# A change to a kernel

A Trainium2 kernel in raw Bass. Each change is traced through the code before it is run; then its result is given, and at the end why.

## The inputs

From the reference program:

~~~python
kernel_name = 'mk_seq_preln_d1_jaxref_r8_dc0886'
_drawn_inputs = setup_inputs
def setup_inputs(seed: int=0):
    np.random.seed(seed)
    _w = jnp.asarray
    def _L0_attn_setup():
        import jax, jax.numpy as jnp
        import numpy as np
        B, L, D = (2, 256, 128)
        H, HD = (16, 64)
        LD = 32
        key = jax.random.key(seed)
        ks = jax.random.split(key, 6)
        s = lambda fan_in: 1.0 / np.sqrt(fan_in)
        x_bld = jax.random.normal(ks[0], (B, L, D), dtype=jnp.float32)
        Wq = jax.random.normal(ks[1], (D, H, HD), dtype=jnp.float32) * s(D)
        Wkv_down = jax.random.normal(ks[2], (D, LD), dtype=jnp.float32) * s(D)
        Wk_up = jax.random.normal(ks[3], (LD, H, HD), dtype=jnp.float32) * s(LD)
        Wv_up = jax.random.normal(ks[4], (LD, H, HD), dtype=jnp.float32) * s(LD)
        Wout = jax.random.normal(ks[5], (H, HD, D), dtype=jnp.float32) * s(H * HD)
        return {'x_bld': x_bld, 'Wq': Wq, 'Wkv_down': Wkv_down, 'Wk_up': Wk_up, 'Wv_up': Wv_up, 'Wout': Wout}
    _L0_attn_in = _L0_attn_setup()
    def _L0_ffn_setup():
        import jax, jax.numpy as jnp
        import numpy as np
        TEMPERATURE = 0.5
        CAPACITY_FACTOR = 1.25
        TOP_K = 1
        key = jax.random.key(seed)
        ks = jax.random.split(key, 5)
        B, S, D, H, E = (4, 256, 128, 256, 8)
        s = 0.02
        return {'x': jax.random.normal(ks[0], (B, S, D), jnp.float32), 'gate_w': jax.random.normal(ks[1], (E, D), jnp.float32) * s, 'gate_b': jnp.zeros((E,), jnp.float32), 'rms_w': jnp.ones((E,), jnp.float32), 'w1': jax.random.normal(ks[2], (E, D, H), jnp.float32) * s, 'b1': jnp.zeros((E, H), jnp.float32), 'w2': jax.random.normal(ks[3], (E, H, D), jnp.float32) * s, 'b2': jnp.zeros((E, D), jnp.float32)}
    _L0_ffn_in = _L0_ffn_setup()
    _d = {'L0_attn_x_bld': _L0_attn_in['x_bld'], 'L0_attn_Wq': _L0_attn_in['Wq'], 'L0_attn_Wkv_down': _L0_attn_in['Wkv_down'], 'L0_attn_Wk_up': _L0_attn_in['Wk_up'], 'L0_attn_Wv_up': _L0_attn_in['Wv_up'], 'L0_attn_Wout': _L0_attn_in['Wout'], 'L0_ffn_gate_w': _L0_ffn_in['gate_w'], 'L0_ffn_gate_b': _L0_ffn_in['gate_b'], 'L0_ffn_rms_w': _L0_ffn_in['rms_w'], 'L0_ffn_w1': _L0_ffn_in['w1'], 'L0_ffn_b1': _L0_ffn_in['b1'], 'L0_ffn_w2': _L0_ffn_in['w2'], 'L0_ffn_b2': _L0_ffn_in['b2']}
    _x0 = _d['L0_attn_x_bld']
    _d['L0_attn_x_bld'] = jax.random.normal(jax.random.fold_in(jax.random.key(seed), 1), (32, 256, 128), dtype=_x0.dtype)
    del _x0
    return _d
def setup_inputs(seed=0):
    import zlib
    import numpy as np
    out = dict(_drawn_inputs(seed))
    spreads = {'L0_ffn_gate_b': (0.0, 0.1),
     'L0_ffn_rms_w': (1.0, 0.2),
     'L0_ffn_b1': (0.0, 0.1),
     'L0_ffn_b2': (0.0, 0.1)}
    factors = {}
    for name, (base, spread) in spreads.items():
        noise = np.random.default_rng([zlib.crc32(name.encode()), seed]).standard_normal(out[name].shape)
        drawn = base * np.exp(spread * noise) if base else spread * noise
        out[name] = jnp.asarray(drawn.astype(out[name].dtype))
    for name, factor in factors.items():
        out[name] = (out[name] * factor).astype(out[name].dtype)
    return out
~~~

## The kernel

This version passes the check below. Parts that the changes do not touch are left out, as marked.

~~~python
import concourse.bass as bass
from concourse import mybir
from contextlib import ExitStack
def preln_block(nc, x, Wq, Wkv, Wk_up, Wv_up, Wout, gate_w, gate_b, rms_w, w1, b1, w2, b2, out):
    F32, F32R, BF16 = mybir.dt.float32, mybir.dt.float32r, mybir.dt.bfloat16
    ALU, ACT, AX = mybir.AluOpType, mybir.ActivationFunctionType, mybir.AxisListType
    B, L, D = x.shape
    _, H, HD = Wq.shape
    C = Wkv.shape[1]
    E, _, FH = w1.shape
    P = 128
    G = P // C
    NG = H // G
    QT = L // P
    NT = B * QT
    NBUF = 3
    PR = 6
    HC = E * FH // P
# ... lines 19 to 25 left out
    KS = 3 * C
# ... lines 27 to 31 left out
    with keep:
        def sem(name):
            return keep.enter_context(nc.semaphore(name))
        def sb(name, shape, dt=F32):
            return keep.enter_context(nc.sbuf_tensor(name, shape, dt))
# ... lines 37 to 41 left out
        ident = sb("ident", [P, P])
        neg_ident = sb("neg_ident", [P, P], F32R)
        w1_raw = sb("w1_raw", [P, E, FH])
        w2_raw = sb("w2_raw", [P, HC, D])
        banks = [keep.enter_context(nc.psum_tensor(f"bank{i}", [P, 512], F32)) for i in range(2)]
        SA = keep.enter_context(nc.psum_tensor("scores_q", [P, 3, 512], F32))
        SB_ = keep.enter_context(nc.psum_tensor("scores_k", [P, 3, 512], F32))
        Qs = [sb(f"Qstack{i}", [P, H, L], F32R) for i in range(NBUF)]
        Ls = [sb(f"Lstack{i}", [P, L], F32R) for i in range(NBUF)]
        Ln = [sb(f"latent{i}", [P, QT, C], F32) for i in range(NBUF)]
        Pr = [sb(f"probs{i}", [P, PG + G * P], F32) for i in range(PR)]
        xn = sb("xn", [P, QT, D], F32)
        xnT = sb("xnT", [P, L], F32)
        xT_hi = sb("xT_hi", [P, L], F32R)
        xT_lo = sb("xT_lo", [P, L], F32R)
        q_hi = sb("q_hi", [P, NG, L], F32R)
        q_lo = sb("q_lo", [P, NG, L], F32R)
        qmax = sb("qmax", [P, H, QT], F32)
        m_hi = sb("m_hi", [H * QT, P], F32R)
        m_lo = sb("m_lo", [H * QT, P], F32R)
# ... lines 62 to 66 left out
        wk_sb = Pr[1][0:C, 0:H * HD]
        wv_sb = Pr[2][0:C, 0:H * HD]
        wo_sb = Pr[3][:, 0:H * HD].rearrange("p (g o) -> p g o", o=D)
        wqT = Pr[4][:, 0:H * HD].rearrange("p (g d) -> p g d", d=D)
# ... lines 71 to 77 stand in the diff
        mask = sb("mask", [P, L])
        one_t = sb("one_t", [P, NG, C], F32)
        neg_half = sb("neg_half", [P, SQ], F32)
        x_in = [sem(f"x_in{i}") for i in range(5)]
        wq_in, wk_in, wo_in, lat_in, ffn_in = sem("wq_in"), sem("wk_in"), sem("wo_in"), sem("lat_in"), sem("ffn_in")
        consts, zeroed = sem("consts"), sem("zeroed")
        ones_set, selects_begun = sem("ones_set"), sem("selects_begun")
        k_zeroed, wT_ready, wT_copied, v_copied = sem("k_zeroed"), sem("wT_ready"), sem("wT_copied"), sem("v_copied")
        A_ready, A_copied, vo_ready, vo_copied = sem("A_ready"), sem("A_copied"), sem("vo_ready"), sem("vo_copied")
        var_ready, rstd_done = sem("var_ready"), sem("rstd_done")
        maxima_begun = sem("maxima_begun")
        stats_done, aggr_done = sem("stats_done"), sem("aggr_done")
# ... lines 90 to 95 stand in the diff
        m_stacked = [sem(f"m_stacked{i}") for i in range(NBUF)]
        scores_ready, max_done = sem("scores_ready"), sem("max_done")
        mT_ready, mhi_done, m_done = sem("mT_ready"), sem("mhi_done"), sem("m_done")
        scoresT_ready, exp_done, masked, summed = sem("scoresT_ready"), sem("exp_done"), sem("masked"), sem("summed")
        o_ready, o_copied, d_ready, rden_done = sem("o_ready"), sem("o_copied"), sem("d_ready"), sem("rden_done")
        on_done, out_ready, x1_done, stats2_done = sem("on_done"), sem("out_ready"), sem("x1_done"), sem("stats2_done")
# ... lines 102 to 109 left out
        def columns(t, k):
            return t[:, 2 * k:2 * k + 2, :].rearrange("p a q -> p (a q)")
# ... lines 112 to 115 left out
        def later(b, k):
            return not isinstance(b, int) or b >= k
        def turn(r, u, k):
            return r + (u + k) // NBUF, (u + k) % NBUF
# ... lines 120 to 129 left out
        b1_rows = sb("b1_rows", [HC, P], F32)
        b1_col = sb("b1_col", [P, HC], F32)
        gw = sb("gw", [E, D], F32)
        gw_parts = sb("gw_parts", [P, 2, E], F32R)
        gate_rows = sb("gate_rows", [1, 2, E], F32)
        b2_rows = sb("b2_rows", [E, D], F32)
        ones = sb("ones", [E, P], F32)
        gate_bc = sb("gate_bc", [P, 2, E], F32)
        zero_col, gelu_of_zero = sb("zero_col", [P, 1]), sb("gelu_of_zero", [P, 1])
        b2_col = sb("b2_col", [D, 1], F32)
# ... lines 140 to 149 left out
        z = sb("z", [P, CT, E], F32)
        ez = sb("ez", [P, CT, E], F32)
        zmax = sb("zmax", [P, CT], F32)
# ... lines 153 to 159 stand in the diff
        b1_in, gw_in, b2_in = sem("b1_in"), sem("gw_in"), sem("b2_in")
        small_ready, gwh_done, small_done, w_hi_done, w_lo_done = [sem(n_) for n_ in
            ("small_ready", "gwh_done", "small_done", "w_hi_done", "w_lo_done")]
        st2 = sb("st2", [P, CT, 6], F32)
        st2_done, aggrs_begun = sem("st2_done"), sem("aggrs_begun")
        fv = sem("fv")
        var_done, rstd2_done, xn2_done, xT2_ready, xhi_done, xlo_done = [sem(n_) for n_ in
            ("var_done", "rstd2_done", "xn2_done", "xT2_ready", "xhi_done", "xlo_done")]
        lg_ready, ms_done, rms_done, z_done, ez_done, norm_done = [sem(n_) for n_ in
            ("lg_ready", "ms_done", "rms_done", "z_done", "ez_done", "norm_done")]
        up_ready, hhi_done, hid_done, hlo_done, down_done = [sem(n_) for n_ in
# ... lines 171 to 181 left out
        def after(c, k):
            return not isinstance(c, int) or c >= k
        with nc.Block() as block:
            @block.sync
            def _(sp):
                sp.dma_start(X[:, 0:FIRST, :], x_tiles[:, 0:FIRST, :]).then_inc(x_in[0], 16)
                sp.dma_start(wq_sb, Wq.rearrange("d h k -> d (h k)")).then_inc(wq_in, 16)
                sp.dma_start(wk_sb, Wk_up.rearrange("c h k -> c (h k)")).then_inc(wk_in, 16)
                sp.dma_start(wv_sb, Wv_up.rearrange("c h k -> c (h k)")).then_inc(wk_in, 16)
                sp.dma_start(X[:, FIRST:SQ, :], x_tiles[:, FIRST:SQ, :]).then_inc(x_in[1], 16)
                sp.dma_start(wo_sb, Wout.rearrange("(g a) k o -> (a k) g o", a=2)).then_inc(wo_in, 16)
                for n in range(1, 4):
                    sp.dma_start(X[:, SQ * n:SQ * n + SQ, :], x_tiles[:, SQ * n:SQ * n + SQ, :]).then_inc(x_in[n + 1], 16)
                sp.dma_start(w1_raw[:, :, :], w1.rearrange("e d f -> d e f")).then_inc(ffn_in, 16)
                sp.dma_start(w2_raw[:, :, :], w2.rearrange("e (a p) d -> p (e a) d", p=P)).then_inc(ffn_in, 16)
                sp.dma_start(gw[:, :], gate_w).then_inc(gw_in, 16)
                sp.dma_start(gate_rows[:, 0, :], gate_b.rearrange("(o e) -> o e", o=1)).then_inc(gw_in, 16)
                sp.dma_start(gate_rows[:, 1, :], rms_w.rearrange("(o e) -> o e", o=1)).then_inc(gw_in, 16)
# ... lines 200 to 221 stand in the diff
                    sp.wait_ge(y_done, c + 1)
                    sp.dma_start(out_tiles[:, bass.ds(c * CT, CT), :], y[u][:, :, :]).then_inc(stored[u], 16)
                chunks(sp, chunk_step)
                for u in range(2):
                    sp.wait_ge(stored[u], 16 * (NC // 2))
            @block.gpsimd
            def _(pool):
                pool.memset(ident[:, :], 0.0).then_inc(zeroed, 1)
# ... lines 230 to 249 left out
                def low_xT(b):
                    pool.wait_ge(xT_copied, b + 1)
                    pool.tensor_tensor(xT_lo[:, :], xnT[:, :], xT_hi[:, :].bitcast(F32), ALU.subtract).then_inc(xT_lo_done, 1)
# ... lines 253 to 256 left out
                def mask_probs(b, t, u):
                    pool.wait_ge(exp_done, NG * b + t + 1)
                    pool.sem_inc(selects_begun, 1)
                    blocks = Pr[(NG * u + t) % PR][:, :].rearrange("p (n q) -> p n q", q=P)
                    for part in (blocks[:, 0:2 * G:2, :], blocks[:, 2 * G:3 * G, :]):
                        ins = pool.affine_select(out=part, in_=part, compare_op=ALU.is_ge, fill=0.0, base=0,
                                                 pattern=[[0, G], [1, P]], channel_multiplier=-1)
                    ins.then_inc(masked, 1)
# ... lines 265 to 269 left out
                def divide(b):
# ... lines 271 to 274 left out
                    pool.tensor_tensor(On[:, :, :], O[:, :, :], rdb[:, :, :], ALU.mult).then_inc(on_done, 1)
# ... lines 276 to 278 left out
                def gates(c):
                    pool.wait_ge(ms_done, c + 1)
                    pool.tensor_tensor(rms[:, :], ms[:, :], neg_half[:, 0:CT], ALU.pow).then_inc(rms_done, 1)
                    pool.wait_ge(z_done, c + 1)
                    pool.tensor_tensor(ez[:, :, :].rearrange("p j e -> p (j e)"), euler[:, :],
                                       z[:, :, :].rearrange("p j e -> p (j e)"), ALU.pow).then_inc(ez_done, 1)
# ... lines 285 to 297 stand in the diff
                    mask_probs(i, 3, u)
                    if isinstance(i, int) and i in (1, 2):
                        root(SQ * (i + 1), SQ, 4 * i + 3)
                batches(pool, step)
                divide(B - 1)
# ... lines 303 to 309 left out
            def _(act):
# ... lines 311 to 315 left out
                for s in range(2):
                    half = slice(HD * s, HD * s + HD)
                    act.activation(wkT[half, :, s, :], SB_[half, 2, 0:H // 2 * C].rearrange("p (g c) -> p g c", c=C),
                                   ACT.Copy).then_inc(wT_copied, 1)
                act.activation(wvT, SB_[:, 2, H // 2 * C:H * C].rearrange("p (g c) -> p g c", c=C), ACT.Copy).then_inc(v_copied, 1)
                def copy_A():
                    act.wait_ge(A_ready, 1)
                    act.activation(A_hi[:, :, :].rearrange("p h c -> p (h c)"), SA[:, 0, :], ACT.Copy, scale=float(HD) ** -0.5)
                    act.activation(A_full, SA[:, 0, :], ACT.Copy, scale=float(HD) ** -0.5).then_inc(A_copied, 1)
                def copy_vo():
                    act.wait_ge(vo_ready, 1)
                    for s in range(2):
                        ins = act.activation(Wvo[:, s::2, :], SB_[:, s, 0:NG // 2 * D].rearrange("p (t o) -> p t o", o=D), ACT.Copy)
# ... lines 329 to 354 stand in the diff
                        act.wait_ge(on_done, b)
                    act.activation(O[:, t, :], banks[int(t != 1)][:, 0:L], ACT.Copy).then_inc(o_copied, 1)
                def exps(b, t, u):
                    act.wait_ge(scoresT_ready, NG * b + t + 1)
                    if t >= 2 and later(b, 1):
                        act.wait_ge(d_ready, b)
                    if t < 2 and later(b, 2):
                        act.wait_ge(d_ready, b - 1)
                    bank = score_banks(b, t)
# ... lines 364 to 405 stand in the diff
                        if more and k == 10:
                            high_x(c + 1, 1 - u)
                        act.wait_ge(up_ready, HC * c + k + 1)
                        if k >= NH or after(c, 1):
                            act.wait_ge(down_done, HC * c + k + 1 - NH)
                        act.activation(h_hi[k % NH][:, :], up_banks[k % RU], ACT.Gelu,
                                       bias=b1_col[:, k:k + 1]).then_inc(hhi_done, 1)
                        act.activation(hid[k % NH][:, :], up_banks[k % RU], ACT.Gelu,
                                       bias=b1_col[:, k:k + 1]).then_inc(hid_done, 1)
                chunks(act, chunk_step)
            @block.vector
            def _(dve):
                dve.memset(wkT, 0.0).then_inc(k_zeroed, 1)
# ... lines 419 to 424 stand in the diff
                        ins = dve.bn_stats(stats[:, k, :], X[:, k, :])
                    ins.then_inc(stats_done, 1)
# ... lines 427 to 431 left out
                    dve.tensor_scalar(std[:, first:first + n], mv[:, first:first + n, 1], EPS, None,
                                      ALU.add).then_inc(var_ready, 1)
                def normalize(b):
                    if later(b, 1):
                        dve.wait_ge(xT_ready, b)
                    for s in range(QT):
                        n = bass.ds(b * QT + s, 1)
                        ins = dve.tensor_scalar(xn[:, s, :], X[:, n, :].rearrange("p o d -> p (o d)"),
# ... lines 440 to 454 stand in the diff
                            if a_ == 0:
                                part, late = bank[:, 0, j * P:j * P + P], mask[:, P:L]
                            else:
                                part, late = bank[:, a_, j % 2 * L:j % 2 * L + L], mask[:, :]
                            ins = dve.tensor_tensor_reduce(part, part, late, 1.0, MASKED, ALU.add, ALU.max,
                                                           qmax[:, G * t + j, min(a_, 1):min(a_, 1) + 1])
                        ins.then_inc(max_done, 1)
                def split_max(b, r, u):
                    dve.wait_ge(mT_ready, b + 1)
                    if later(b, 1):
                        rr, uu = turn(r, u, -1)
                        dve.wait_ge(m_stacked[uu], 32 * (rr + 1))
# ... lines 467 to 544 left out
                def finish(c, r, u):
# ... lines 546 to 549 left out
                    for k in range(CT):
                        n = bass.ds(c * CT + k, 1)
                        ins = dve.scalar_tensor_tensor(y[u][:, k, :], bank_y[:, k * D:k * D + D], norm[u][:, k:k + 1],
                                                       X[:, n, :].rearrange("p o d -> p (o d)"), ALU.mult, ALU.add)
                    ins.then_inc(y_done, 1)
                def low_weights(k):
                    dve.wait_ge(w_hi_done, k + 1)
                    raw, high, low = ((w1_raw, w1_hi, w1_lo), (w2_raw, w2_hi, w2_lo))[k]
# ... lines 558 to 588 stand in the diff
                normalize(2)
                dve.wait_ge(consts, 3)
                for t in range(NG):
                    maxima(0, t)
# ... lines 593 to 597 left out
                def step(i, r, u, ahead):
# ... lines 599 to 607 left out
                    if not ahead:
                        low_x(0, 0)
                        dve.wait_ge(small_done, 1)
# ... lines 611 to 621 stand in the diff
                        normalize_chunk(0, 0)
                    if ahead:
                        maxima(i + 1, 3)
                        split_max(i + 1, *turn(r, u, 1))
# ... lines 626 to 666 left out
            def _(pe):
# ... lines 668 to 683 left out
                def weights_vo():
                    pe.wait_ge(wo_in, 16)
                    pe.wait_ge(v_copied, 1)
                    for h in range(H):
                        g, s, t, j = h // 2, h % 2, h % G, h // G
                        rows = slice(HD * s, HD * s + HD)
                        ins = pe.matmul(SB_[C * j:C * j + C, s, t // 2 * D:t // 2 * D + D], wvT[rows, g, :], wo_sb[rows, g, :],
                                        start=True, stop=True)
                    ins.then_inc(vo_ready, 1)
# ... lines 693 to 721 stand in the diff
                    before = 2 if isinstance(b, int) and b == 0 else 1
                    for a_ in some:
                        if t >= before or later(b, 1):
                            pe.wait_ge(max_done, 3 * (NG * b + t - before) + a_ + 1)
                        if t == 0 and a_ == 0 and later(b, 1):
                            pe.wait_ge(m_done, b)
                        for j in range(G) if a_ == 0 else range(2 * a_ - 2, 2 * a_):
                            h = G * t + j
                            if a_ == 0:
                                ins = pe.matmul(bank[:, 0, j * P:j * P + P], Qs[u][0:KS, h, 0:P], Ls[u][0:KS, 0:P],
                                                start=True, stop=True)
                            else:
                                ins = pe.matmul(bank[:, a_, j % 2 * L:j % 2 * L + L], Qs[u][0:KS, h, P:L], Ls[u][0:KS, :],
                                                start=True, stop=True)
                        ins.then_inc(scores_ready, 1)
                def scores_T(b, t, u):
                    K = KS + 2
                    bank = score_banks(b, t)
                    for a_ in range(2):
                        h = G * t + 2 * a_
                        pe.matmul(bank[:, a_, :], Ls[u][0:K, 0:P], Qs[u][0:K, h:h + 2, :].rearrange("p h q -> p (h q)"),
                                  start=True, stop=True)
                    pe.matmul(bank[:, 2, :], Ls[u][0:K, P:L], Qs[u][0:K, G * t:G * t + G, P:L],
                              start=True, stop=True).then_inc(scoresT_ready, 1)
# ... lines 746 to 751 left out
                def weigh(b, t, u, bank):
                    pe.wait_ge(masked, NG * b + t + 1)
                    for s, j, p, q in parts(u, t):
                        ins = pe.matmul(bank[C * j:C * j + C, q], Ln[u][:, s, :], p, start=(s == 0), stop=(s == 1),
                                        skip_group_check=True)
                    ins.then_inc(o_ready, 1)
                def sums(b, u, bank):
                    for t in range(NG):
# ... lines 760 to 766 left out
                        else:
                            pe.wait_ge(masked, NG * b + t + 1)
                            for s, j, p, q in parts(u, t):
                                ins = pe.matmul(bank[C * j:C * j + C, q], one_t[:, t, :], p, start=False, stop=(s == 1),
                                                skip_group_check=True)
# ... lines 772 to 791 left out
                def logits(c, u):
                    pe.wait_ge(xlo_done, c + 1)
                    for k in range(CT):
# ... lines 795 to 798 left out
                        ins = pe.matmul(bank_x(c)[:, at:at + E], x_lo[u][:, tok], gw_parts[:, 0, :], start=False, stop=True,
                                        skip_group_check=True)
# ... lines 801 to 815 left out
                def turn_y(c):
# ... lines 817 to 819 left out
                    for j in range(CT):
                        ins = pe.transpose(bank_y[:, j * D:j * D + D], yT[:, j * P:j * P + P], ident[:, :])
                    ins.then_inc(yT_turned, 1)
                def turn_small():
# ... lines 824 to 837 stand in the diff
                pe.wait_ge(lat_lo_done, 1)
                queries(0, 1)
                pe.wait_ge(neg_ready, 1)
                queries_rest(0, 0)
                queries_rest(0, 1)
# ... lines 843 to 850 stand in the diff
                queries_rest(1, 0)
                queries_rest(1, 1)
# ... lines 853 to 935 stand in the diff
                batches(pe, step)
                pe.wait_ge(exp_done, NG * B)
                def chunk_step(c, r, u, more):
                    if not after(c, 1):
# ... lines 940 to 984 left out
~~~

## The check

Each version is built for the chip and then run in the instruction-level simulator with its race detector on. The run must end, and the outputs must be finite and agree with the reference within bounds. A version can fail by a data race, a semaphore race, a deadlock, NaN or inf, wrong values, a read of memory that it has not written, or a refusal by the build. The simulator fills memory that was never written with NaN and refuses most reads of bytes that still belong to an earlier tile. The race detector takes semaphore waits and drains, with what follows from them, as order. Queue order serves between TensorE's matmuls and transposes, except in the row-tile case below; on another engine it does not order a compute instruction's write after an earlier compute instruction's read, whatever the distance. It also counts as data races, when nothing orders them, two engines on one PSUM bank and 32-partition quadrant, reads included; two matmuls from different row tiles of one tiling mode into one bank and quadrant; and two Pool instructions in which different Q7 cores both read or both write the same 16 partitions, the cores being counted from each operand's start partition. A wait on an engine's compute instruction covers its earlier compute instructions. Most reads of SBUF or PSUM bytes last written under another tensor's name are refused, padding included.

## Change 1, to the kernel above

~~~diff
--- before.py
+++ after.py
@@ -71,7 +71,8 @@
         wkT = Pr[5][:, 0:H * C].rearrange("p (g s c) -> p g s c", s=2, c=C)
         wvT = Pr[5][:, H * C:H * C + H // 2 * C].rearrange("p (g c) -> p g c", c=C)
         wlat = sb("wlat", [P, C], F32)
-        wlat_hi, wlat_lo = sb("wlat_hi", [P, 3, C], F32R), sb("wlat_lo", [P, 3, C], F32R)
+        wlat_hi, wlat_lo = sb("wlat_hi", [P, KS], F32R), sb("wlat_lo", [P, KS], F32R)
+        less_high, both = sb("less_high", [P, KS], F32R), sb("both", [P, C], F32R)
         A_hi, A_lo = sb("A_hi", [P, H, C], F32R), sb("A_lo", [P, H, C], F32R)
         A_full = O[:, 0:H * C // L, :].rearrange("p t q -> p (t q)")
         Wvo = sb("Wvo", [P, NG, D], F32)
@@ -90,6 +91,7 @@
         xn_ready, xT_ready, xT_copied, xT_lo_done = sem("xn_ready"), sem("xT_ready"), sem("xT_copied"), sem("xT_lo_done")
         wlat_hi_done, wlat_done, A_lo_done = sem("wlat_hi_done"), sem("wlat_done"), sem("A_lo_done")
         lat_ready, lat_hi_done, lat_lo_done = sem("lat_ready"), sem("lat_hi_done"), sem("lat_lo_done")
+        lat_rest, select_zeroed, select_ready = sem("lat_rest"), sem("select_zeroed"), sem("select_ready")
         q_ready, q_hi_done, q_rest, q_lo_done = sem("q_ready"), sem("q_hi_done"), sem("q_rest"), sem("q_lo_done")
         neg_ready, rdb_in = sem("neg_ready"), sem("rdb_in")
         q_stacked = [[sem(f"q_stacked{i}_{t}") for t in range(NG)] for i in range(NBUF)]
@@ -153,7 +155,7 @@
         g = sb("g", [P, CT], F32)
         norm = [sb(f"norm{u}", [P, CT], F32) for u in range(2)]
         def bank_x(c):
-            return SB_[:, 0, :] if after(c, 1) else banks[0][:, :]
+            return SB_[:, 0, :] if after(c, 1) else banks[1][:, :]
         bank_y = SB_[:, 1, :]
         up_banks = [SB_[:, 2, :], SA[:, 0, :], SA[:, 1, :], SA[:, 2, :]]
         sum_banks = [banks[1], banks[0]]
@@ -200,22 +202,34 @@
                 sp.dma_start(b2_rows[:, :], b2).then_inc(b2_in, 16)
                 sp.dma_start(b1_rows[:, :], b1.rearrange("e (a p) -> (e a) p", p=P)).then_inc(b1_in, 16)
                 def stack_q(b, r, u):
-                    for k, src, done in ((0, q_hi, q_hi_done), (2, q_hi, q_hi_done), (1, q_lo, q_lo_done)):
-                        sp.wait_ge(done, 2 * b + 2)
-                        for t in range(NG):
-                            sp.dma_start(Qs[u][k * C:(k + 1) * C, G * t:G * t + G, :].bitcast(F32),
-                                         src[t * C:(t + 1) * C, :, :].bitcast(F32)).then_inc(q_stacked[u][t], 16)
+                    sp.wait_ge(q_hi_done, 2 * b + 2)
+                    for t in range(NG):
+                        sp.dma_start(Qs[u][0:2 * C, G * t:G * t + G, :].rearrange("p h q -> p (h q)").bitcast(F32),
+                                     q_hi[t * C:(t + 1) * C, :, :].rearrange("c j q -> c (j q)").bitcast(F32).unsqueeze(1).to_broadcast(
+                                         [C, 2, G * L])).then_inc(q_stacked[u][t], 16)
+                    sp.wait_ge(q_lo_done, 2 * b + 2)
+                    for t in range(NG):
+                        sp.dma_start(Qs[u][2 * C:KS, G * t:G * t + G, :].bitcast(F32),
+                                     q_lo[t * C:(t + 1) * C, :, :].bitcast(F32)).then_inc(q_stacked[u][t], 16)
+                def stack_m(b, r, u):
+                    sp.wait_ge(m_done, b + 1)
+                    for k, src in enumerate((m_hi, m_lo)):
+                        sp.dma_start(Qs[u][KS + k:KS + k + 1, :, :].rearrange("o h (s q) -> o (h s) q", q=P).bitcast(F32),
+                                     src[:, :].bitcast(F32)).then_inc(m_stacked[u], 16)
                 def spread_sums(b):
                     sp.wait_ge(rden_done, b + 1)
                     for t in range(NG):
                         sp.dma_start(rdb[:, t, :], rden[t::NG, :].unsqueeze(1).to_broadcast([P // NG, NG, L])).then_inc(rdb_in, 16)
                 stack_q(0, 0, 0)
                 stack_q(1, 0, 1)
+                stack_m(0, 0, 0)
                 def step(i, r, u, ahead):
                     if later(i, 1):
                         spread_sums(i - 1)
                     if ahead >= 2:
                         stack_q(i + 2, *turn(r, u, 2))
+                    if ahead:
+                        stack_m(i + 1, *turn(r, u, 1))
                 batches(sp, step)
                 spread_sums(B - 1)
                 def chunk_step(c, r, u, more):
@@ -285,13 +299,13 @@
                 def step(i, r, u, ahead):
                     if ahead == 1:
                         rsqrt_var(0, 0)
+                    if ahead >= 2:
+                        low_xT(i + 2)
                     mask_probs(i, 0, u)
-                    if ahead >= 2:
-                        low_xT(i + 2)
                     sum_probs(i, 0, u)
-                    mask_probs(i, 1, u)
                     if later(i, 1):
                         divide(i - 1)
+                    mask_probs(i, 1, u)
                     mask_probs(i, 2, u)
                     sum_probs(i, 1, u)
                     sum_probs(i, 2, u)
@@ -329,26 +343,28 @@
                     ins.then_inc(vo_copied, 1)
                 def copy_xT(b):
                     act.wait_ge(xT_ready, b + 1)
-                    act.activation(xT_hi[:, :], banks[0][:, 0:L], ACT.Copy)
-                    act.activation(xnT[:, :], banks[0][:, 0:L], ACT.Copy).then_inc(xT_copied, 1)
+                    act.activation(xT_hi[:, :], banks[1][:, 0:L], ACT.Copy)
+                    act.activation(xnT[:, :], banks[1][:, 0:L], ACT.Copy).then_inc(xT_copied, 1)
+                def copy_tokens(u):
+                    return act.activation(Ln[u][:, :, :].rearrange("p s c -> p (s c)"), banks[1][:, L:L + QT * C], ACT.Copy)
                 def high_latents(b, u):
                     act.wait_ge(lat_ready, b + 1)
-                    act.activation(Ls[u][0:KS, :], banks[0][0:KS, 0:L], ACT.Copy)
-                    act.activation(Ln[u][:, :, :].rearrange("p s c -> p (s c)"), banks[0][:, L:L + QT * C],
-                                   ACT.Copy).then_inc(lat_hi_done, 1)
-                def high_queries(b, before):
+                    act.activation(Ls[u][0:KS, :], banks[1][0:KS, 0:L], ACT.Copy).then_inc(lat_hi_done, 1)
+                    if later(b, 1):
+                        copy_tokens((u + NBUF - 1) % NBUF)
+                def low_latents(b, u):
+                    act.wait_ge(lat_rest, b + 1)
+                    act.activation(Ls[u][0:2 * C, :], banks[1][0:2 * C, 0:L], ACT.Copy).then_inc(lat_lo_done, 1)
+                def stacks_gone(before):
                     if before is not None:
                         for t in range(NG):
-                            act.wait_ge(q_stacked[before[1]][t], 16 * 3 * (before[0] + 1))
-                    for dst, ready, done in ((q_hi, q_ready, q_hi_done), (q_lo, q_rest, q_lo_done)):
-                        for k in range(2):
-                            act.wait_ge(ready, 2 * b + k + 1)
-                            act.activation(columns(dst, k), banks[1 - k][:, :], ACT.Copy).then_inc(done, 1)
-                def stack_m(b, r, u):
-                    act.wait_ge(m_done, b + 1)
-                    for k, src in enumerate((m_hi, m_lo)):
-                        act.dma_start(Qs[u][KS + k:KS + k + 1, :, :].rearrange("o h (s q) -> o (h s) q", q=P).bitcast(F32),
-                                     src[:, :].bitcast(F32)).then_inc(m_stacked[u], 16)
+                            act.wait_ge(q_stacked[before[1]][t], 16 * 2 * (before[0] + 1))
+                def high_half(b, k):
+                    act.wait_ge(q_ready, 2 * b + k + 1)
+                    act.activation(columns(q_hi, k), banks[k][:, :], ACT.Copy).then_inc(q_hi_done, 1)
+                def low_half(b, k):
+                    act.wait_ge(q_rest, 2 * b + k + 1)
+                    act.activation(columns(q_lo, k), banks[k][:, :], ACT.Copy).then_inc(q_lo_done, 1)
                 def copy_o(b, t):
                     act.wait_ge(o_ready, NG * b + t + 1)
                     if later(b, 1):
@@ -364,42 +380,54 @@
                     act.activation(Pr[(NG * u + t) % PR][:, 0:PG], bank[:, :, :].rearrange("p a q -> p (a q)"), ACT.Exp).then_inc(exp_done, 1)
                 copy_xT(0)
                 high_latents(0, 0)
+                low_latents(0, 0)
                 copy_A()
-                high_queries(0, None)
+                high_half(0, 0)
+                high_half(0, 1)
+                low_half(0, 0)
+                low_half(0, 1)
                 copy_vo()
                 copy_xT(1)
                 high_latents(1, 1)
-                high_queries(1, (0, 0))
+                low_latents(1, 1)
+                stacks_gone((0, 0))
+                high_half(1, 0)
+                high_half(1, 1)
+                low_half(1, 0)
+                low_half(1, 1)
                 def high_x(c, u):
                     act.wait_ge(xT2_ready, c + 1)
                     act.activation(x_hi[u], bank_x(c), ACT.Copy).then_inc(xhi_done, 1)
-                stack_m(0, 0, 0)
                 def step(i, r, u, ahead):
+                    if ahead >= 2:
+                        copy_xT(i + 2)
                     exps(i, 0, u)
                     if ahead >= 2:
-                        copy_xT(i + 2)
-                    if ahead == 1:
+                        high_latents(i + 2, (u + 2) % NBUF)
+                        low_latents(i + 2, (u + 2) % NBUF)
+                        stacks_gone(turn(r, u, 1))
+                        high_half(i + 2, 0)
+                    elif ahead:
+                        act.wait_ge(lat_ready, B + 1)
+                        copy_tokens((u + 1) % NBUF).then_inc(lat_hi_done, 1)
                         act.wait_ge(ffn_in, 32)
                         act.activation(w1_hi, w1_raw[:, :, :], ACT.Copy).then_inc(w_hi_done, 1)
-                    if not ahead:
+                    else:
                         high_x(0, 0)
                     exps(i, 1, u)
-                    if ahead == 1:
+                    if ahead >= 2:
+                        high_half(i + 2, 1)
+                        low_half(i + 2, 0)
+                        low_half(i + 2, 1)
+                    elif ahead:
                         act.activation(w2_hi, w2_raw[:, :, :], ACT.Copy).then_inc(w_hi_done, 1)
                         act.wait_ge(small_done, 1)
-                    if ahead >= 2:
-                        high_latents(i + 2, (u + 2) % NBUF)
-                        high_queries(i + 2, turn(r, u, 1))
                     exps(i, 2, u)
-                    copy_o(i, 0)
-                    copy_o(i, 1)
                     exps(i, 3, u)
                     if not ahead:
                         act.activation(gelu_of_zero[:, :], zero_col[:, :], ACT.Gelu)
-                    if ahead:
-                        stack_m(i + 1, *turn(r, u, 1))
-                    copy_o(i, 2)
-                    copy_o(i, 3)
+                    for t in range(NG):
+                        copy_o(i, t)
                 batches(act, step)
                 def chunk_step(c, r, u, more):
                     for k in range(HC):
@@ -419,6 +447,7 @@
                 for u in range(NBUF):
                     ins = dve.memset(Ls[u][KS:P, :].bitcast(F32), -1.0)
                 ins.then_inc(ones_set, 1)
+                dve.memset(less_high[:, :].bitcast(F32), 0.0).then_inc(select_zeroed, 1)
                 def token_stats(piece, load, first, n):
                     dve.wait_ge(x_in[load], 16)
                     for k in range(first, first + n):
@@ -440,15 +469,11 @@
                                                 mv[:, n, 0:1].rearrange("p o d -> p (o d)"), rstd[:, n],
                                                 ALU.subtract, ALU.mult)
                     ins.then_inc(xn_ready, 1)
-                def low_latents(b, u):
-                    dve.wait_ge(lat_hi_done, b + 1)
-                    dve.tensor_tensor(Ls[u][2 * C:KS, :], banks[0][2 * C:KS, 0:L], Ls[u][2 * C:KS, :].bitcast(F32),
-                                      ALU.subtract).then_inc(lat_lo_done, 1)
-                def maxima(b, t, some=(0, 1, 2)):
+                def maxima(b, t):
                     bank = query_banks(b, t)
                     if t == 0 and later(b, 1):
                         dve.wait_ge(mT_ready, b)
-                    for a_ in some:
+                    for a_ in range(3):
                         dve.wait_ge(scores_ready, 3 * (NG * b + t) + a_ + 1)
                         dve.sem_inc(maxima_begun, 1)
                         for j in range(G) if a_ == 0 else range(2 * a_ - 2, 2 * a_):
@@ -558,31 +583,37 @@
                     dve.tensor_tensor(low, raw[:, :, :], high.bitcast(F32), ALU.subtract).then_inc(w_lo_done, 1)
                 def small_weights():
                     dve.wait_ge(small_ready, 1)
-                    dve.tensor_copy(gw_parts[:, 0, :], banks[0][:, HC:HC + E]).then_inc(gwh_done, 1)
+                    dve.tensor_copy(gw_parts[:, 0, :], banks[1][:, HC:HC + E]).then_inc(gwh_done, 1)
                     dve.wait_ge(gwh_done, 1)
-                    dve.tensor_tensor(gw_parts[:, 1, :], banks[0][:, HC:HC + E], gw_parts[:, 0, :].bitcast(F32), ALU.subtract)
-                    dve.tensor_copy(gate_bc[:, 0, :], banks[0][:, HC + E:HC + 2 * E])
-                    dve.tensor_scalar(gate_bc[:, 1, :], banks[0][:, HC + 2 * E:HC + 3 * E], 2.0, None, ALU.mult)
-                    dve.tensor_copy(b1_col[:, :], banks[0][:, 0:HC])
-                    dve.tensor_copy(b2_col[:, :], banks[0][:, D:D + 1]).then_inc(small_done, 1)
+                    dve.tensor_tensor(gw_parts[:, 1, :], banks[1][:, HC:HC + E], gw_parts[:, 0, :].bitcast(F32), ALU.subtract)
+                    dve.tensor_copy(gate_bc[:, 0, :], banks[1][:, HC + E:HC + 2 * E])
+                    dve.tensor_scalar(gate_bc[:, 1, :], banks[1][:, HC + 2 * E:HC + 3 * E], 2.0, None, ALU.mult)
+                    dve.tensor_copy(b1_col[:, :], banks[1][:, 0:HC])
+                    dve.tensor_copy(b2_col[:, :], banks[1][:, D:D + 1]).then_inc(small_done, 1)
                 dve.wait_ge(lat_in, 16)
-                thrice = wlat[:, :].unsqueeze(1).to_broadcast([P, 3, C])
-                dve.tensor_copy(wlat_hi[:, :, :], thrice).then_inc(wlat_hi_done, 1)
-                dve.wait_ge(wlat_hi_done, 1)
-                dve.tensor_tensor(wlat_lo[:, :, :], thrice, wlat_hi[:, :, :].bitcast(F32), ALU.subtract).then_inc(wlat_done, 1)
+                def twice(w):
+                    return w[:, 0:2 * C].rearrange("p (c r) -> p c r", r=2)
+                wlat2 = wlat[:, :].unsqueeze(2).to_broadcast([P, C, 2])
+                dve.tensor_copy(twice(wlat_hi), wlat2).then_inc(wlat_hi_done, 1)
+                dve.tensor_copy(wlat_hi[:, 2 * C:KS], wlat[:, :]).then_inc(wlat_hi_done, 1)
+                dve.wait_ge(wlat_hi_done, 2)
+                dve.tensor_tensor(twice(wlat_lo), wlat2, twice(wlat_hi).bitcast(F32), ALU.subtract).then_inc(wlat_done, 1)
+                dve.tensor_tensor(wlat_lo[:, 2 * C:KS], wlat[:, :], wlat_hi[:, 2 * C:KS].bitcast(F32),
+                                  ALU.subtract).then_inc(wlat_done, 1)
                 token_stats(0, 0, 0, FIRST)
                 dve.wait_ge(consts, 1)
                 dve.tensor_scalar(neg_ident[:, :], ident[:, :], -1.0, None, ALU.mult).then_inc(neg_ready, 1)
+                dve.wait_ge(select_zeroed, 1)
+                dve.tensor_scalar(twice(less_high)[:, :, 1], ident[:, 0:2 * C:2], -1.0, None, ALU.mult).then_inc(select_ready, 1)
+                dve.tensor_tensor(both[:, :], ident[:, 0:2 * C:2], ident[:, 1:2 * C:2], ALU.add).then_inc(select_ready, 1)
                 dve.wait_ge(rstd_done, 1)
                 normalize(0)
                 normalize(1)
-                low_latents(0, 0)
                 token_stats(1, 1, FIRST, SQ - FIRST)
                 dve.wait_ge(A_copied, 1)
                 dve.tensor_tensor(A_lo[:, :, :].rearrange("p h c -> p (h c)"), A_full,
                                   A_hi[:, :, :].rearrange("p h c -> p (h c)").bitcast(F32), ALU.subtract).then_inc(A_lo_done, 1)
                 token_stats(2, 2, SQ, SQ // 2)
-                low_latents(1, 1)
                 token_stats(3, 2, SQ + SQ // 2, SQ // 2)
                 token_stats(4, 3, 2 * SQ, SQ // 2)
                 dve.wait_ge(rstd_done, 2)
@@ -611,11 +642,7 @@
                         gate_in(0)
                         low_weights(0)
                     if ahead:
-                        maxima(i + 1, 2, (0,))
-                    if ahead >= 2:
-                        low_latents(i + 2, (u + 2) % NBUF)
-                    if ahead:
-                        maxima(i + 1, 2, (1, 2))
+                        maxima(i + 1, 2)
                     if ahead == 2:
                         chunk_stats(0, 0)
                     if ahead == 1:
@@ -693,29 +720,33 @@
                 def transpose_x(b):
                     pe.wait_ge(xn_ready, b + 1)
                     for s in range(QT):
-                        ins = pe.transpose(banks[0][:, s * P:s * P + P], xn[:, s, :], ident[:, :])
+                        ins = pe.transpose(banks[1][:, s * P:s * P + P], xn[:, s, :], ident[:, :])
                     ins.then_inc(xT_ready, 1)
-                def latents_by_token(b):
-                    pe.wait_ge(xT_copied, b + 1)
+                def latents_by_token(u):
                     for s in range(QT):
-                        pe.matmul(banks[0][:, L + s * C:L + s * C + C], xnT[:, s * P:s * P + P], wlat[:, :],
-                                  start=True, stop=True)
+                        ins = pe.matmul(banks[1][:, L + s * C:L + s * C + C], Ls[u][0:2 * C, s * P:s * P + P], both[0:2 * C, :],
+                                        start=True, stop=True)
+                    return ins
                 def latents(b):
                     pe.wait_ge(xT_lo_done, b + 1)
                     for m, (w, xs) in enumerate(((wlat_hi, xT_hi), (wlat_lo, xT_hi), (wlat_hi, xT_lo))):
-                        ins = pe.matmul(banks[0][0:KS, 0:L], w[:, :, :].rearrange("p k c -> p (k c)"), xs[:, :],
-                                        start=(m == 0), stop=(m == 2))
+                        ins = pe.matmul(banks[1][0:KS, 0:L], w[:, :], xs[:, :], start=(m == 0), stop=(m == 2),
+                                        skip_group_check=True)
                     ins.then_inc(lat_ready, 1)
+                def latents_rest(b, u):
+                    pe.wait_ge(lat_hi_done, b + 1)
+                    pe.matmul(banks[1][0:KS, 0:L], less_high[0:KS, :], Ls[u][0:KS, :], start=False, stop=True,
+                              skip_group_check=True).then_inc(lat_rest, 1)
                 def queries(b, k):
                     for t in range(2 * k, 2 * k + 2):
                         for m, (w, xs) in enumerate(((A_hi, xT_hi), (A_lo, xT_hi), (A_hi, xT_lo))):
-                            ins = pe.matmul(banks[1 - k][:, t % 2 * L:t % 2 * L + L],
+                            ins = pe.matmul(banks[k][:, t % 2 * L:t % 2 * L + L],
                                             w[:, G * t:G * t + G, :].rearrange("p h c -> p (h c)"), xs[:, :],
                                             start=(m == 0 and t % 2 == 0), stop=(m == 2), skip_group_check=True)
                     ins.then_inc(q_ready, 1)
                 def queries_rest(b, k):
                     pe.wait_ge(q_hi_done, 2 * b + k + 1)
-                    pe.matmul(banks[1 - k][:, :], neg_ident[:, :], columns(q_hi, k), start=False, stop=True,
+                    pe.matmul(banks[k][:, :], neg_ident[:, :], columns(q_hi, k), start=False, stop=True,
                               skip_group_check=True).then_inc(q_rest, 1)
                 def scores(b, t, u, some=(0, 1, 2)):
                     bank = query_banks(b, t)
@@ -824,14 +855,15 @@
                     pe.wait_ge(gw_in, 48)
                     pe.wait_ge(b2_in, 16)
                     pe.wait_ge(b1_in, 16)
-                    pe.transpose(banks[0][:, 0:HC], b1_rows[:, :], ident[0:HC, 0:HC])
-                    pe.transpose(banks[0][:, HC:HC + E], gw[:, :], ident[0:E, 0:E])
-                    pe.matmul(banks[0][:, HC + E:HC + 3 * E], ones[0:1, :], gate_rows[:, :, :].rearrange("o a e -> o (a e)"), start=True, stop=True)
-                    pe.matmul(banks[0][:, D:D + 1], b2_rows[:, :], ones[:, 0:1], start=True, stop=True).then_inc(small_ready, 1)
+                    pe.transpose(banks[1][:, 0:HC], b1_rows[:, :], ident[0:HC, 0:HC])
+                    pe.transpose(banks[1][:, HC:HC + E], gw[:, :], ident[0:E, 0:E])
+                    pe.matmul(banks[1][:, HC + E:HC + 3 * E], ones[0:1, :], gate_rows[:, :, :].rearrange("o a e -> o (a e)"), start=True, stop=True)
+                    pe.matmul(banks[1][:, D:D + 1], b2_rows[:, :], ones[:, 0:1], start=True, stop=True).then_inc(small_ready, 1)
                 transpose_x(0)
-                pe.wait_ge(wlat_done, 1)
-                latents_by_token(0)
+                pe.wait_ge(wlat_done, 2)
                 latents(0)
+                pe.wait_ge(select_ready, 2)
+                latents_rest(0, 0)
                 weights_A()
                 pe.wait_ge(A_lo_done, 1)
                 queries(0, 0)
@@ -843,8 +875,10 @@
                 weights_vo()
                 pe.wait_ge(q_lo_done, 2)
                 transpose_x(1)
-                latents_by_token(1)
+                pe.wait_ge(xT_copied, 2)
+                latents_by_token(0)
                 latents(1)
+                latents_rest(1, 1)
                 queries(1, 0)
                 pe.wait_ge(lat_lo_done, 2)
                 queries(1, 1)
@@ -853,83 +887,94 @@
                 pe.wait_ge(ones_set, 1)
                 pe.wait_ge(vo_copied, 1)
                 for t in range(NG):
-                    pe.wait_ge(q_stacked[0][t], 16 * 3)
+                    pe.wait_ge(q_stacked[0][t], 16 * 2)
                     scores(0, t, 0)
                 transpose_max(0)
                 pe.wait_ge(q_lo_done, 4)
-                pe.wait_ge(q_stacked[1][0], 16 * 3)
+                pe.wait_ge(q_stacked[1][0], 16 * 2)
                 scores(1, 0, 1)
-                def scores_of(b, t, r, u, some=(0, 1, 2)):
-                    pe.wait_ge(q_stacked[u][t], 16 * 3 * (r + 1))
-                    scores(b, t, u, some)
                 def step(i, r, u, ahead):
                     r1, u1 = turn(r, u, 1)
-                    pe.wait_ge(m_stacked[u], 32 * (r + 1))
+                    r2, u2 = turn(r, u, 2)
+                    if ahead:
+                        pe.wait_ge(q_stacked[u1][1], 16 * 2 * (r1 + 1))
+                        scores(i + 1, 1, u1, (0, 1))
                     if later(i, 1):
-                        pe.wait_ge(exp_done, NG * i - (0 if ahead else 1))
-                    scores_T(i, 0, u)
-                    if ahead:
-                        scores_of(i + 1, 1, r1, u1)
-                    if later(i, 1):
-                        pe.wait_ge(rden_done, i)
+                        pe.wait_ge(o_copied, NG * i)
                     if ahead >= 2:
                         transpose_x(i + 2)
                     elif ahead:
                         turn_small()
+                        latents_by_token(u1).then_inc(lat_ready, 1)
                     else:
                         transpose_chunk(0)
+                    pe.wait_ge(m_stacked[u], 32 * (r + 1))
+                    if later(i, 1):
+                        pe.wait_ge(exp_done, NG * i)
+                    scores_T(i, 0, u)
+                    if ahead:
+                        scores(i + 1, 1, u1, (2,))
+                    if ahead >= 2:
+                        pe.wait_ge(xT_copied, i + 3)
+                        latents_by_token(u1)
+                        if later(i, 1):
+                            pe.wait_ge(rden_done, i)
+                        pe.wait_ge(xT_lo_done, i + 3)
+                        queries(i + 2, 0)
+                        latents(i + 2)
                     pe.wait_ge(exp_done, NG * i + (1 if ahead else 0))
                     scores_T(i, 1, u)
-                    if ahead >= 2:
-                        latents_by_token(i + 2)
-                        scores_of(i + 1, 2, r1, u1, (0,))
-                        latents(i + 2)
+                    if ahead:
+                        pe.wait_ge(q_stacked[u1][2], 16 * 2 * (r1 + 1))
+                        scores(i + 1, 2, u1, (0,))
+                    if ahead >= 2:
+                        latents_rest(i + 2, u2)
+                    if ahead:
                         scores(i + 1, 2, u1, (1,))
-                        if later(i, 1):
-                            pe.wait_ge(o_copied, NG * i)
-                        queries(i + 2, 0)
-                        scores(i + 1, 2, u1, (2,))
+                    if ahead >= 2:
                         pe.wait_ge(lat_lo_done, i + 3)
                         queries(i + 2, 1)
-                        scores_of(i + 1, 3, r1, u1, (0,))
+                    if ahead:
+                        scores(i + 1, 2, u1, (2,))
+                    if ahead >= 2:
                         queries_rest(i + 2, 0)
-                        queries_rest(i + 2, 1)
-                    elif ahead:
-                        scores_of(i + 1, 2, r1, u1)
-                        scores_of(i + 1, 3, r1, u1, (0,))
-                    else:
+                    if ahead:
+                        pe.wait_ge(q_stacked[u1][3], 16 * 2 * (r1 + 1))
+                        scores(i + 1, 3, u1, (0,))
+                    if not ahead:
                         pe.wait_ge(small_done, 1)
                         logits(0, 0)
                     pe.wait_ge(exp_done, NG * i + (2 if ahead else 1))
                     scores_T(i, 2, u)
+                    if ahead >= 2:
+                        queries_rest(i + 2, 1)
                     if ahead:
                         scores(i + 1, 3, u1, (1, 2))
-                    if ahead >= 2:
-                        pe.wait_ge(q_lo_done, 2 * i + 5)
-                    else:
-                        pe.wait_ge(o_copied, NG * i)
-                    weigh(i, 0, u, banks[1])
-                    if ahead >= 2:
-                        pe.wait_ge(q_lo_done, 2 * i + 6)
-                    elif ahead:
-                        pe.wait_ge(small_done, 1)
-                    else:
-                        pe.wait_ge(ms_done, 1)
-                    weigh(i, 1, u, banks[0])
                     pe.wait_ge(exp_done, NG * i + (3 if ahead else 2))
                     scores_T(i, 3, u)
-                    pe.wait_ge(o_copied, NG * i + 2)
+                    if ahead >= 2:
+                        pe.wait_ge(q_lo_done, 2 * i + 6)
                     if later(i, 1):
                         project(i - 1, banks[0], (0,))
                     if ahead:
                         transpose_max(i + 1)
                     if later(i, 1):
                         project(i - 1, banks[0], (1,))
-                    if ahead >= 2:
-                        scores_of(i + 2, 0, *turn(r, u, 2))
-                    weigh(i, 2, u, banks[1])
+                    if ahead == 1:
+                        pe.wait_ge(small_done, 1)
+                        pe.wait_ge(lat_hi_done, B + 1)
+                    elif not ahead:
+                        pe.wait_ge(ms_done, 1)
+                    weigh(i, 0, u, banks[1])
                     if later(i, 1):
                         pe.wait_ge(x1_done, i)
+                    weigh(i, 1, u, banks[0])
+                    pe.wait_ge(o_copied, NG * i + 1)
+                    weigh(i, 2, u, banks[1])
+                    if ahead >= 2:
+                        pe.wait_ge(q_stacked[u2][0], 16 * 2 * (r2 + 1))
+                        scores(i + 2, 0, u2)
+                    pe.wait_ge(o_copied, NG * i + 2)
                     sums(i, u, banks[0])
                     pe.wait_ge(o_copied, NG * i + 3)
                     weigh(i, 3, u, banks[1])
~~~

### Trace

1. The hunks, in the diff's order.
- `wlat_hi`/`wlat_lo` become `[P, KS]`; `less_high [P, KS]` and `both [P, C]` are added.
- Semaphores `lat_rest`, `select_zeroed`, `select_ready` are added.
- `bank_x(0)` moves to `banks[1]`.
- SP: `stack_q` uses two DMAs per t, one broadcasting `q_hi`; `stack_m` moves here from ACT.
- Pool: `low_xT(i+2)` and `divide(i-1)` move earlier.
- ACT: copies of xT and latents read `banks[1]`; `copy_tokens`, `low_latents`, `stacks_gone`, `high_half`, `low_half` are added; the step is reordered.
- DVE: `less_high` memset, no `low_latents`, no partial `maxima`, small weights from `banks[1]`, new weight layout.
- PE: transposes and latents in `banks[1]`, `latents_by_token` from `Ls`, new `latents_rest`, queries in `banks[k]`, `turn_small` in `banks[1]`, new prologue and step.

2. Sizes: C=32, P=128, G=4, NG=4, KS=96, L=256, QT=2, H=16, D=128, B=32. Growth is under 1 KiB per partition (`less_high` 384 B, `both` 128 B), so no space sum is needed.

3. Does the interleaved layout compute the same product? `twice(wlat_hi)` puts channel c in columns 2c and 2c+1, with a plain copy in 64..95. `latents` gives `banks[1][0:96, 0:256]` rows in that order. `less_high` has -1 at row 2c, column 2c+1. `latents_rest` with `start=False` therefore leaves row 2c as the latent and makes row 2c+1 the latent minus its high part. `low_latents` writes rows 0..63. `Qs` rows 2c and 2c+1 both hold `q_hi[c]` through `unsqueeze(1).to_broadcast([C, 2, G * L])`, and rows 64..95 hold `q_lo`. The sum is hi·hi + hi·lo + lo·hi, as intended. `both` has ones at rows 2c and 2c+1 of column c, so the token form is high plus low. The values hold.

4. Initialisation of `less_high` and `both`. The memset increments `select_zeroed`; DVE waits for 1 before the strided write. Two increments of `select_ready` are awaited by `pe.wait_ge(select_ready, 2)` before `latents_rest(0, 0)`. `both` is complete by the same count. `wlat_hi_done` 2 and `wlat_done` 2 match two increments each. Every byte is written before its read.

5. Written bits of `banks[1]`. `latents` has `start` at m=0, then accumulates; the trn2 zero region is the bank in the written quadrants. Between `latents(i + 2)` and `latents_rest(i + 2, u2)` PE issues only `scores_T(i, 1, u)` and `scores(i+1, 2, u1, (0,))`, which go to the score banks. No start hits `banks[1]`, so the bits of columns 0..255 stay set. For b=1, `latents_by_token(0)` comes before `latents(1)`; its columns 256..319 keep their data, since clearing touches bits only. This closes.

6. Semaphore counts of the stacks. Each `q_stacked[i][t]` now gets 32 per use, and the waits are `16 * 2 * (r + 1)` and `16 * 2 * (before[0] + 1)`. `m_stacked` still gets 32 and `split_max` waits for `32 * (rr + 1)`. The counts agree.

7. Could the SP order block? At step i SP runs `spread_sums(i - 1)`, `stack_q(i + 2)`, `stack_m(i + 1)`. `rden_done` i comes from `sums` of step i-1; the queries of i+2 are issued in PE step i; `transpose_max(i + 1)` follows them and has no wait on `m_stacked` of i+1. PE waits for `q_stacked[u2][0]` only after all those. ACT waits first for `xT_ready` i+3, and PE issues `transpose_x(i + 2)` before `scores_T(i, 0, u)`. No cycle shows in the printed lines; the body of `divide` is partly left out.

8. Now the handover of `banks[1]` between PE and ACT for b=0. `high_latents(0, 0)` copies `banks[1][0:KS, 0:L]` and increments `lat_hi_done` to 1. `later(0, 1)` is false, so no further read precedes `low_latents`, which waits for `lat_rest` 1. `latents_rest(0, 0)` waits for `lat_hi_done` 1. Ordered.

9. The same for b=1. ACT runs, in `high_latents(1, 1)`:
`act.activation(Ls[u][0:KS, :], banks[1][0:KS, 0:L], ACT.Copy).then_inc(lat_hi_done, 1)`
and then `copy_tokens((u + NBUF - 1) % NBUF)`, here `copy_tokens(0)`, which reads `banks[1][:, 256:320]` on all 128 partitions. The increment to 2 sits on the first copy, not on the token copy. PE runs `pe.wait_ge(lat_hi_done, 2)` and at once the `latents_rest(1, 1)` matmul, writing `banks[1][0:96, 0:256]`. Is the token copy ordered with that matmul? A wait on a compute instruction covers it and its engine's earlier compute instructions, and the token copy is later. In the other direction `low_latents` waits for `lat_rest` 2, but it comes after the token copy in ACT's queue and cannot hold it back. `copy_tokens(0)` has no wait of its own. Nothing orders the pair.

10. Do disjoint columns save it? The columns are 0..255 and 256..319, but bank and quadrants 0, 1 and 2 are shared. The Trainium skill's PSUM page says a TensorE write and a ScalarE read in one bank and quadrant raise a collision even at disjoint columns, and asks for guarding by bank and quadrant. The check counts this as a data race. The pattern repeats for every i+2 from 2 to 31.

11. The later read is fine: `queries(1, 1)` waits for `lat_lo_done` 2, which follows the token copy in ACT's queue.

12. The `ahead == 1` step. `turn_small()` ends with `.then_inc(small_ready, 1)` on a matmul to `banks[1]`; PE then runs `latents_by_token(u1).then_inc(lat_ready, 1)` into `banks[1]` columns 256..319. DVE waits for `small_ready` 1 and reads `banks[1]` with `gw_parts` and the following copies. ACT's `copy_tokens` after `lat_ready` B+1 also reads that bank beside DVE's reads with no printed order between them, so this is a second conflict. It comes long after b=1.

13. The move of `project`, `weigh` and `sums`: `weigh(i, 1, u, banks[0])` follows `x1_done` i, and `weigh(i, 0, u, banks[1])` follows `q_lo_done` 2i+6 or, near the end, `small_done` and `lat_hi_done` B+1, and in the last step `ms_done` 1. These handovers close.

14. Weighing. The arithmetic, initialisation and counts hold, and no legality problem was found in the new operands. The first fault met is in the prologue: `copy_tokens(0)` on ACT against `latents_rest(1, 1)` on PE, one bank and shared quadrants, unordered under every schedule. The `banks[1]` sharing around `turn_small` is a later fault of the same kind. The forecast is a data race reported as a PSUM bank conflict.

Verdict before the run: it fails with a data race (chance of passing: 4 in 100).

### Result

The version failed with a data race.

~~~text
PsumBankConflict: PSUM bank conflict (core 0): PE WRITE(bank1) and the earlier Activation READ(bank1) both use PSUM bank 1, partitions 0-31, and nothing orders them: the earlier instruction is Activation instruction #21 and engine PE is only synchronized with Activation instructions through #20.
Prior Instruction I-816 : ACT Activation out=[dt.float32@latent0_set:[[64, 128], [1, 64]]] in=[dt.float32@bank1_set+256:[[512, 128], [1, 64]], 0, 1, 0] func=ActivationFunctionType.Copy 
Current Instruction I-4012 :  PE Matmult wait:S[lat_hi_done]>=2 out=[dt.float32@bank1_set:[[512, 96], [1, 256]]] in=[dt.float32r@Lstack1_set:[[256, 96], [1, 256]], dt.float32r@less_high_set:[[96, 96], [1, 96]]] start_tensor_calc=False stop_tensor_calc=True tile_size=(128, 128) tile_position=(0, 0)  update:S[lat_rest]++1
~~~

## Trying a fix

Step 9 found it: PE's `lat_hi_done` >= 2 reaches Activation #20, while token copy #21 (I-816) still reads bank 1 beside I-4012. The increment belongs on the last bank read. Step 12's sharing also needs order: token copy first, then `turn_small()`.

~~~diff
--- before.py
+++ after.py
@@ -350,7 +350,8 @@
                 def high_latents(b, u):
                     act.wait_ge(lat_ready, b + 1)
-                    act.activation(Ls[u][0:KS, :], banks[1][0:KS, 0:L], ACT.Copy).then_inc(lat_hi_done, 1)
+                    ins = act.activation(Ls[u][0:KS, :], banks[1][0:KS, 0:L], ACT.Copy)
                     if later(b, 1):
-                        copy_tokens((u + NBUF - 1) % NBUF)
+                        ins = copy_tokens((u + NBUF - 1) % NBUF)
+                    ins.then_inc(lat_hi_done, 1)
                 def low_latents(b, u):
                     act.wait_ge(lat_rest, b + 1)
@@ -402,4 +403,7 @@
                     if ahead >= 2:
                         copy_xT(i + 2)
+                    elif ahead:
+                        act.wait_ge(lat_ready, B + 1)
+                        copy_tokens((u + 1) % NBUF).then_inc(lat_hi_done, 1)
                     exps(i, 0, u)
                     if ahead >= 2:
@@ -409,6 +413,4 @@
                         high_half(i + 2, 0)
                     elif ahead:
-                        act.wait_ge(lat_ready, B + 1)
-                        copy_tokens((u + 1) % NBUF).then_inc(lat_hi_done, 1)
                         act.wait_ge(ffn_in, 32)
                         act.activation(w1_hi, w1_raw[:, :, :], ACT.Copy).then_inc(w_hi_done, 1)
@@ -905,6 +907,7 @@
                         transpose_x(i + 2)
                     elif ahead:
+                        latents_by_token(u1).then_inc(lat_ready, 1)
+                        pe.wait_ge(lat_hi_done, B + 1)
                         turn_small()
-                        latents_by_token(u1).then_inc(lat_ready, 1)
                     else:
                         transpose_chunk(0)
~~~

The `lat_hi_done` increment now follows the token copy, so every `latents_rest` waits for both reads; its counts stay the same. Near the end, ACT copies tokens before `exps(i, 0, u)`, and PE waits for that copy before `turn_small()`, which precedes DVE's reads. PE has already waited for `o_copied` NG * i, so ACT can reach the copy without `scores_T(i, 0, u)`. The remaining risk is a hidden fault in the reordered steps or left-out lines. Chance of passing: 77 in 100.

The patched version passed the check.

The pass confirms the moved increment. The token reordering for step 12 was not tested alone, so its need is not proven, and the version was not run on a chip. The patch cures the fault and keeps the change. It makes PE wait for ACT's last token copy before `turn_small()`. With the first order kept, a DVE wait for `lat_hi_done` B+1 in `small_weights` could instead hold DVE's reads behind the token matmuls and their copy; whether that wait is free of deadlock rests on left-out lines. "every `latents_rest` waits for both reads" is false for b=0, which has one read.

## Why change 1 failed

The check states the rule: a wait on an engine's compute instruction covers that instruction and its earlier compute instructions, and a PSUM bank is guarded per 32-partition quadrant, whichever columns are used. Before the change the increment stood on the `Ln` copy, the last read of the bank in `high_latents`.

A chip could be harmed too, when the two accesses overlap in time: by the Trainium skill's PSUM page, colliding reads mostly get wrong data.

The trace in hindsight. The forecast was right, and step 9 decided it. Step 7's claim that `transpose_max(i + 1)` "has no wait on `m_stacked` of i+1" rests on left-out lines. Step 12's second conflict, around `turn_small`, was not reached in the failing run; the patched version orders it by issuing and copying the tokens first. Its pass also bears out, in the simulator, the stack order and operand values that steps 3 to 7 closed.

To carry over. When a PSUM reader comes after the instruction that signals another engine, check that some wait of the next writer covers the last read of that bank and quadrant, even where the write uses other columns. Putting the increment on that last read is one way.
